# A change to a kernel

A Trainium2 kernel in raw Bass. Each change is traced through the code before it is run; then its result is given, and at the end why.

## The inputs

From the reference program:

~~~python
kernel_name = 'mk_gnn_preln_d2_gnn_r8_0d58ae'
~~~

The reference program's inputs, by name, type and shape:

~~~text
x: float32 [12500, 128]
src: int32 [400000]
dst: int32 [400000]
edge_type_16: int32 [400000]
edge_weight: float32 [400000]
L1_gnn_weight: float32 [8, 128, 128]
L1_gnn_alpha: float32 [16, 8]
L1_gnn_bias: float32 [128]
L1_gnn_w_self: float32 [128, 128]
L1_gnn_ln_gamma: float32 [128]
L1_gnn_ln_beta: float32 [128]
~~~

## The kernel

This version passes the check below. Parts that the changes do not touch are left out, as marked.

~~~python
import numpy as np
import concourse.bass as bass
import concourse.mybir as mybir
from contextlib import ExitStack
F32 = mybir.dt.float32
BF16 = mybir.dt.bfloat16
I32 = mybir.dt.int32
U32 = mybir.dt.uint32
ALU = mybir.AluOpType
ACT = mybir.ActivationFunctionType
AX = mybir.AxisListType
def after(engine, sem, value):
    if not isinstance(value, int) or value > 0:
        engine.wait_ge(sem, value)
class Links:
    def __init__(self, engine, sem):
        self.engine, self.sem, self.base, self.at = engine, sem, 0, 0
    def inc(self, instruction):
        instruction.then_inc(self.sem, 1)
        self.at += 1
    def wait(self):
        self.engine.wait_ge(self.sem, self.base + self.at)
    def __call__(self, instruction):
        self.inc(instruction)
        self.wait()
# ... lines 26 to 28 left out
    tasks, last = [], {}
# ... lines 30 to 46 left out
def build(nc, x, src, dst, etype, ew, weight, alpha, bias, w_self, gamma, beta, out):
    P = 128
    N, D = x.shape
    E = src.shape[0]
    BASES = weight.shape[0]
    TYPES = alpha.shape[0]
    N_BLOCKS = -(-N // P)
    N_PAD = N_BLOCKS * P
    LAST_ROWS = N - (N_BLOCKS - 1) * P
    CHUNKS = E // P
    EXTRA = N_BLOCKS - 1
    UNROLL = 8
    LEAD, SUM_BANKS = 4, 3
    STEPS = CHUNKS + EXTRA
    SPANS = -(-STEPS // P)
    NATC = -(-CHUNKS // P)
    NATW = NATC * P
    WHOLE = CHUNKS // P
    REST = CHUNKS - WHOLE * P
    GB = 7
    GROUPS = N_BLOCKS // GB
    GW = GB * P
    RING = GROUPS // 2
    HW = D + 1
    EPS = 1e-5
    SORT = 4
    GC = SORT * P
    GS = GC + EXTRA
    FULL = WHOLE // SORT
    LC = CHUNKS - FULL * GC
    LS = LC + EXTRA
    L_STEPS = FULL * GS + LS
    G_SPANS, L_SPANS = -(-GS // P), -(-LS // P)
    SLOTS = 32
    ORDER = list(range(FULL - 1)) + [FULL, FULL - 1]
    BY_POOL = 11
    BEHIND = 4
    CREDIT = P
    HALF_SRC = N_BLOCKS // 2 * P
    PAD_KEY = float(np.array([8159 << 18], np.uint32).view(np.float32)[0])
    QT = 4
    LAG = EXTRA
    BIAS_AT = 400
    BATCH = 8
    EARLY = list(range(SLOTS + 4, SLOTS + 4 + 3 * 544, 3))
    FETCH_LEAD = 12
    BATCHES = len(EARLY) // BATCH
    STAGES = SLOTS // BATCH
    assert E % P == 0 and D == P and 0 < REST < P and GROUPS * GB == N_BLOCKS
# ... lines 96 to 104 left out
    def parts_of(t):
        return 5 if tasks[t][0] == "compare" else 2 if tasks[t][2] == 7 else 1
# ... lines 107 to 114 left out
    move_at, at = {}, 0
    for t in moves:
        earlier = [u for u in compares if u < t]
        at = max(slot_end[tasks[t][5]] + 7, slot_end[earlier[-3]] + 1, at + 4)
# ... lines 119 to 126 left out
        for part, at in enumerate((8, 12, 16, 20, 24)):
            turn_at[0, P * (m - 2) + at] = (part, 0, m)
    group_at, at = {}, table_at
    for g in range(FULL + 1):
        for part in range(4):
# ... lines 132 to 139 left out
    COUNTED = (0, 9, 12, GROUPS)
    c = ExitStack()
    with c:
        def sb(name, shape, dt=F32):
            return c.enter_context(nc.sbuf_tensor(name, shape, dt))
        def sem(name):
            return c.enter_context(nc.semaphore(name))
        def several(name, n):
            return [sem(f"{name}_{k}") for k in range(n)]
        def two(name):
            return several(name, 2)
        def dram(name, shape, dt=F32):
            return nc.dram_tensor(name, shape, dt, kind="Internal").ap()
        def sems(names):
            return [sem(n) for n in names.split()]
# ... lines 155 to 159 left out
        base = sb("base", [P, 2 * NATW + N_BLOCKS * HW + HW])
        kw, Y = base[:, 0:2 * NATW], base[:, 2 * NATW:2 * NATW + N_BLOCKS * HW]
        Y_FIRST = 2 * NATW + N_BLOCKS * HW
        rings = sb("rings", [P, SLOTS * HW])
        ring3 = rings[:, :].rearrange("p (s f) -> p s f", f=HW)
# ... lines 165 to 204 left out
        ends = [sb(f"ends_{k}", [1, NATW // 4], I32) for k in range(2)]
        wself, rows = base[:, Y_FIRST:Y_FIRST + D], sb("rows", [P, 3, D])
        alph = sb("alph", [P, TYPES * BASES])
        bns, mv = sb("bns", [P, 2, GB, 6]), sb("mv", [P, 2, GB, 2])
        rstd, nmr = sb("rstd", [P, 2, GB]), sb("nmr", [P, 2, GB])
        O = sb("O", [P, UNROLL, P])
        opener = sb("opener", [P, 4], U32)
        held = sb("held", [P, 2, 2 * P])
        wmat = work[:, 0:TYPES * D].rearrange("p (t f) -> p t f", f=D)
        wb = work[:, 2048:2048 + BASES * D].rearrange("p (b f) -> p b f", f=D)
        src_a = work[:, 3072:3584]
        key_v, key_n = (work[:, 3584 + k * 512:4096 + k * 512].bitcast(I32) for k in range(2))
        key_f = work[:, 4608:5120]
# ... lines 218 to 223 left out
        SUMS, AHEAD = 6, 3
        x1 = [walk[:, a:a + GW].rearrange("p (b f) -> p b f", f=P)
              for a in [k * GW for k in range(3)] + [NATW + k * GW for k in range(3)]]
        xin = [a.rearrange("p (b f) -> p b f", f=P) for a in
               (work[:, 8 * GW:9 * GW], wgts[:, 2048:2048 + GW], work[:, 6144:6144 + GW])]
        typed = [work[:, 2048:4096], work[:, 4096:6144], wgts[:, 0:2048]]
        h_tr = held[:, :, 0:P]
        HALF = GROUPS // 2
# ... lines 232 to 237 left out
        bank = [c.enter_context(nc.psum_tensor(f"bank{k}", [P, 512], F32)) for k in range(8)]
        load, small_loaded = [sem(f"load{k}") for k in range(5)], sem("small_loaded")
        iotas_made, zero_made, consts_ready, edges_ready = sems("iotas_made zero_made consts_ready edges_ready")
# ... lines 241 to 250 left out
        XS, RS = 4, 3
# ... lines 252 to 256 left out
        rows_gathered = several("rows_gathered", SLOTS)
        landed, slot_free = several("landed", 3), several("slot_free", 3)
        onehot_ready, step_summed, y_added = (several(n, 3) for n in ("onehot_ready", "step_summed", "y_added"))
# ... lines 260 to 266 left out
        ht_made, ht_copied, typed_made, typed_by_act, typed_by_dve, products_done, self_added = \
            sems("ht_made ht_copied typed_made typed_by_act typed_by_dve products_done self_added")
        typed_stored, sums_stored = several("typed_stored", 3), several("sums_stored", 3)
        y_zeroed, ones_set, blocks_stored, piece_ready = sems("y_zeroed ones_set blocks_stored piece_ready")
        early_stored = several("early_stored", STAGES)
# ... lines 272 to 274 left out
        def rows_of(t, g, n=GB):
            return t[g * GW:g * GW + n * P, :].rearrange("(b p) f -> p b f", p=P)
        def y_group(g):
            return Y[:, g * (GB * HW):(g + 1) * (GB * HW)].rearrange("p (b f) -> p b f", f=HW)
        def flat(a, p):
            return a[:, pieces[p][0] * P:(pieces[p][-1] + 1) * P]
        def halves(a, p, d):
            y = d if d < 7 else d - 7
            v = flat(a, p).rearrange("p (n two s) -> p n two s", two=2, s=1 << y)
            return v[:, :, 0, :], v[:, :, 1, :]
        def like(a, p, d):
            y = d if d < 7 else d - 7
            n = len(pieces[p]) * P // 2
            return a[:, 0:n].rearrange("p (n s) -> p n s", s=1 << y)
        def node_group(g):
            return (g + GROUPS // 2) % GROUPS
        def rows_out(queue, g):
            n = node_group(g)
            if n == GROUPS - 1:
                queue.dma_start(rows_of(out, n, GB - 1), sums[g][:, 0:GB - 1, :]).then_inc(out_stored, 16)
                queue.dma_start(out[(N_BLOCKS - 1) * P:N, :], sums[g][0:LAST_ROWS, GB - 1, :]).then_inc(out_stored, 16)
            else:
                queue.dma_start(rows_of(out, n), sums[g]).then_inc(out_stored, 16)
        def group(g):
            return len(pieces[g]), (GC if g < FULL else LC), (GS if g < FULL else LS), g * GC, g * GS
        early_at = {n: r for r, n in enumerate(EARLY)}
        at_piece = {g: (sum(LC if h == FULL else GC for h in ORDER[:k]), sum(LS if h == FULL else GS for h in ORDER[:k]))
                    for k, g in enumerate(ORDER)}
        OPENERS = 9
        filled, landing_of, staging_of = [16 if k < OPENERS else 0 for k in range(SLOTS)], [{}, {}, {}], {}
        for p in range(3):
            if p == 2:
                for r in range(len(EARLY)):
                    filled[r % SLOTS] += 16
                    staging_of[r] = filled[r % SLOTS]
            for n in range(CHUNKS):
                if p < 2 or n not in early_at:
                    filled[n % SLOTS] += 16
                    landing_of[p][n] = filled[n % SLOTS]
        def piece_of(n):
            return next(g for g in reversed(ORDER) if n >= at_piece[g][0])
        def key_unit(u):
            cols = slice(2 * u * P, min(2 * u + 2, NATC) * P)
            return slice(0, P if 2 * u < WHOLE else REST), cols
        def first_step(p, n):
            if p < 2:
                return n
            first, step = at_piece[piece_of(n)]
            return step + n - first
        def column(p, n):
            return n if p < 2 else piece_of(n) * GC + n - at_piece[piece_of(n)][0]
        def span_number(p, g, m):
            return m if p == 0 else SPANS + g * G_SPANS + m
        def span_sources(p, g, m):
            tiles = NATC if p == 0 else len(pieces[g])
            return [(k, m - k) for k in range(2) if 0 <= m - k < tiles]
        @block.sync
        def _(sp):
            def tiles_in(to, of, loaded):
                full = WHOLE * P
                sp.dma_start(to[0:REST, full:NATW], of[full * P:E].rearrange("(p e) -> p e", e=P)).then_inc(loaded, 16)
                sp.dma_start(to[:, 0:full].rearrange("p (t e) -> p t e", e=P),
                             of[0:full * P].rearrange("(t p e) -> p t e", p=P, e=P)).then_inc(loaded, 16)
            def x_in(g):
                k = g % XS
                after(sp, x_used, g - XS + 1)
                if g == GROUPS - 1:
                    sp.dma_start(grp[k][:, 0:GB - 1, :], rows_of(x, g, GB - 1)).then_inc(x_or_early_loaded[k], 16)
                    sp.dma_start(grp[k][0:LAST_ROWS, GB - 1, :], x[(N_BLOCKS - 1) * P:N, :]).then_inc(x_or_early_loaded[k], 16)
                else:
                    sp.dma_start(grp[k], rows_of(x, g)).then_inc(x_or_early_loaded[k], 16)
# ... lines 346 to 352 left out
            sp.dma_start(alph[:, :], alpha.rearrange("t b -> (t b)").partition_broadcast(P)).then_inc(small_loaded, 16)
            sp.dma_start(wself, w_self).then_inc(small_loaded, 16)
            for k, v in enumerate((gamma, beta, bias)):
                sp.dma_start(rows[:, k, :], v.partition_broadcast(P)).then_inc(small_loaded, 16)
# ... lines 357 to 363 left out
            def relay(p):
# ... lines 365 to 367 left out
                for n in range(CHUNKS + BEHIND):
                    if n < CHUNKS:
                        if n in landing_of[p]:
                            sp.wait_ge(rows_gathered[n % SLOTS], landing_of[p][n])
                        else:
                            r = early_at[n]
# ... lines 374 to 383 left out
                    if 0 <= m < CHUNKS - SLOTS and (m % 2 or m == CHUNKS - SLOTS - 1):
# ... lines 385 to 389 left out
                        blk = (word >> (7 * (at % 4))) & (P - 1) if at % 4 else word & (P - 1)
                        sp.wait_ge(step_summed[p], blk + (first_step(p, m) + 1))
                        sp.sem_inc(slot_free[p], 1 + m % 2)
            for p in range(2):
# ... lines 394 to 407 left out
            for k in range(BATCHES):
                h = k % STAGES * BATCH
                for r in range(k * BATCH, (k + 1) * BATCH):
                    sp.wait_ge(rows_gathered[r % SLOTS], staging_of[r])
                sp.dma_start(early_d[k * BATCH * P:(k + 1) * BATCH * P, :].rearrange("(q p) f -> p q f", p=P),
                             ring3[:, h:h + BATCH, 0:D]).then_inc(early_stored[k % STAGES], 16)
            for k in range(STAGES):
                sp.wait_ge(early_stored[k], 16 * ((BATCHES - k + STAGES - 1) // STAGES))
            sp.wait_ge(row_loaded, 32)
            for k in range(3):
                sp.wait_ge(sums_stored[k], 16 * ((GROUPS - k + 2) // 3))
            sp.wait_ge(blocks_stored, N_BLOCKS)
            relay(2)
            for g in range(GROUPS):
# ... lines 422 to 425 left out
        def _(pool):
            def rows_at(ap):
                return bass.IndirectOffsetOnAxis(ap=ap, axis=0)
            dst_rows = dst.rearrange("(c e) -> c e", e=P)
            pool.iota(iota_i, pattern=[[1, P]], base=0, channel_multiplier=0).then_inc(iotas_made, 1)
            pool.iota(part_i[:, :], pattern=[[0, 1]], base=0, channel_multiplier=1).then_inc(iotas_made, 1)
            pool.iota(node_i, pattern=[[P, N_BLOCKS]], base=0, channel_multiplier=1).then_inc(iotas_made, 1)
            pool.memset(zero[:, :], 0.0).then_inc(zero_made, 1)
            def open_queue(slot, k, parts, of):
                pool.indirect_dma_start(ring3[0:parts, slot, 0:of.shape[1]], None, of,
                                        rows_at(opener[0:parts, k:k + 1]), bounds_check=N - 1, oob_is_err=False) \
                    .then_inc(rows_gathered[slot], 16)
            for k, first in enumerate((0, N - P // 2, N)):
                pool.iota(opener[:, k:k + 1], pattern=[[0, 1]], base=first, channel_multiplier=1) \
                    .then_inc(iotas_made, 1)
            pool.wait_ge(iotas_made, 6)
            for slot, k in enumerate((0, 1, 2, 2, 1, 0)):
                open_queue(slot, k, P, x)
            open_queue(6, 0, P // 2, x)
            open_queue(7, 0, P // 4, x)
            open_queue(8, 0, P, x.rearrange("n (k f) -> (n k) f", k=2))
            for slot in range(OPENERS):
                pool.wait_ge(rows_gathered[slot], 16)
            pool.wait_ge(chunk_ready, 1)
            for g in range(GROUPS):
                h = g % 3
                after(pool, rows_counted, g - 2)
                for b in range(GB):
                    pool.indirect_dma_start(drow[:, h, b, :], None, dst_rows,
                                            rows_at(chunk_u[:, g * GB + b:g * GB + b + 1])) \
                        .then_inc(dst_rows_loaded[h], 16)
            for p in range(2):
# ... lines 458 to 463 left out
                if p == 0:
                    pool.wait_ge(edges_copied, -(-NATC // 4))
                for n in range(CHUNKS):
                    after(pool, slot_free[p], n - SLOTS + 1)
                    pool.indirect_dma_start(ring3[:, n % SLOTS, 0:D], None, tabs_d[p], rows_at(src_t[:, n:n + 1])) \
                        .then_inc(rows_gathered[n % SLOTS], 16)
            pool.wait_ge(step_summed[1], STEPS)
            pool.memset(ring3[:, :, D:HW], 1.0).then_inc(ones_set, 1)
            need = [pool.value_load(dst[(g + 1) * GC * P - 1:(g + 1) * GC * P].unsqueeze(0))
                    .with_bounds(min_val=0, max_val=N - 1) for g in range(piece_of(EARLY[-1]) + 1)]
            pool.wait_ge(ones_set, 1)
            for r, n in enumerate(EARLY):
                k, g = r // BATCH, piece_of(n)
                if r == 0 or piece_of(EARLY[r - 1]) != g:
                    pool.wait_ge(blocks_stored, ((need[g] >> 7) & (P - 1)) + 1)
                    pool.sem_inc(piece_ready, 1)
                if r % BATCH == 0:
                    after(pool, early_stored[k % STAGES], 16 * (k // STAGES))
                pool.indirect_dma_start(ring3[:, r % SLOTS, 0:D].bitcast(I32), None, typed_d,
                                        rows_at(idx_s[:, column(2, n):column(2, n) + 1])) \
                    .then_inc(rows_gathered[r % SLOTS], 16)
            for n in range(CHUNKS):
                if n < SLOTS and n % BATCH == 0:
                    k = n // BATCH
                    pool.wait_ge(early_stored[k], 16 * ((BATCHES - k + STAGES - 1) // STAGES))
                if n == SLOTS:
                    pool.wait_ge(blocks_stored, N_BLOCKS)
                if n in early_at:
                    continue
                after(pool, slot_free[2], n - SLOTS + 1)
                pool.indirect_dma_start(ring3[:, n % SLOTS, 0:D].bitcast(I32), None, typed_d,
                                        rows_at(idx_s[:, column(2, n):column(2, n) + 1])) \
                    .then_inc(rows_gathered[n % SLOTS], 16)
            for g in range(BY_POOL):
                pool.wait_ge(scaled_rows, g + 1)
# ... lines 499 to 502 left out
        def _(pe):
# ... lines 504 to 509 left out
            pe.matmul(bank[3][:, 0:N_BLOCKS], upto, hist, start=True, stop=False)
            pe.matmul(bank[3][:, 0:N_BLOCKS], ones_sq[:, :], cumx, start=False, stop=True).then_inc(cum_made, 1)
            pe.transpose(bank[4][0:NATC, 0:P], first_f[:, 2, :], ident[:, :]).then_inc(ends_turned, 1)
            pe.wait_ge(src_cast, 1)
# ... lines 514 to 520 left out
            for k in range(len(COUNTED) - 1):
                a, b = COUNTED[k] * GB, COUNTED[k + 1] * GB
                pe.wait_ge(upto_ready, k + 1)
                pe.matmul(bank[2][:, a:b], shift, upto_n[:, a:b], start=True, stop=False)
                pe.matmul(bank[2][:, a:b], wrap, upto_x[:, a:b], start=False, stop=True).then_inc(before_made, 1)
            pe.matmul(bank[3][0:EXTRA, 0:1], upto_n[:, 0:EXTRA], last_p[:, :], start=True, stop=True) \
                .then_inc(before_made, 1)
            def key_move(p):
                a, b = pieces[p][0], pieces[p][-1] + 1
                pe.wait_ge(keys_made, p + 1)
                pe.wait_ge(load[3], 32)
                after(pe, moved, p)
                for of, to, made in ((nat_s, bank[6], moved_k), (nat_w, bank[7], moved_w)):
                    for j in range(a, b):
                        w = P if j < WHOLE else REST
                        tr = pe.transpose(to[:, (j - a) * P:(j - a) * P + w], of[0:w, j * P:(j + 1) * P],
                                          ident[0:w, 0:w])
                    tr.then_inc(made, 1)
            def move(t, which):
                p, before = tasks[t][1], tasks[t][5]
                a, to, made = (keys, bank[6], moved_k) if which == 0 else (wgts, bank[7], moved_w)
                if which == 0:
                    pe.wait_ge(tasks_done, before + 1)
                after(pe, moved, n_pieces + nth_move[t])
                v = flat(a, p)
                for q in range(len(pieces[p])):
                    tr = pe.transpose(to[:, q * P:(q + 1) * P], v[:, q * P:(q + 1) * P], ident[:, :])
                tr.then_inc(made, 1)
# ... lines 549 to 565 left out
            def turn_part(p, part, g, m):
# ... lines 567 to 574 left out
                elif part == 3:
# ... lines 576 to 585 left out
                    mm.then_inc(rel_made, 1)
            def step(p, s, word_at, landing, o, to, width):
                shift = 7 * (word_at % 4)
                if word_at % 4 == 0:
                    word[0] = pe.value_load(words[p // 2][0:1, word_at // 4:word_at // 4 + 1]) \
                        .with_bounds(min_val=0, max_val=(1 << 28) - 1)
                left = (word[0] >> shift) & (P - 1) if shift else word[0] & (P - 1)
                due = left + (landing + 1 - N_BLOCKS + CREDIT)
                slot = (due + (-CREDIT - 1) % SLOTS) % SLOTS
                if s == 0 or p == 2 and s % 2 == 0:
                    pe.wait_ge(onehot_ready[p], min(s + 2, STEPS if p < 2 else L_STEPS))
                elif s % 2 == 0:
                    pe.wait_ge(y_added[p], s - 1)
                pe.wait_ge(landed[p], due)
                pe.matmul(to[:, 0:width], O[:, o, :], rings[:, bass.ds(slot * HW, width)],
                          start=True, stop=True).then_inc(step_summed[p], 1)
            word = [None]
            pe.wait_ge(dst_ready, 1)
# ... lines 604 to 623 left out
            def transposed(b):
                pe.wait_ge(h_written[1], b + 1)
                after(pe, ht_copied, b - 1)
                pe.transpose(bank[b % 2][:, 0:P], Y[:, b * HW:b * HW + D], ident[:, :]).then_inc(ht_made, 1)
            pe.wait_ge(wmat_made, 1)
            pe.wait_ge(span_done, span_number(1, FULL, L_SPANS))
            pe.wait_ge(small_loaded, 80)
            def edge_step(i):
                s = CHUNKS + i
                if s < STEPS:
                    pe.wait_ge(y_added[1], s - 1 if i < LAG else s)
                    step(1, s, s, s, s % LEAD, bank[6 + (i % 2 if i < LAG else 0)], D)
            for i in range(LAG):
                edge_step(i)
            for b in range(N_BLOCKS):
                edge_step(LAG + b)
                if b == 0:
                    transposed(0)
                if b + 1 < N_BLOCKS:
                    transposed(b + 1)
                pe.wait_ge(ht_copied, b + 1)
                for q in range(QT):
                    if b:
                        pe.wait_ge(typed_by_act if q % 2 == 0 else typed_by_dve, 2 * (b - 1) + q // 2 + 1)
                    pe.matmul(bank[2 + q][:, :], h_tr[:, b % 2, :],
                              wmat[:, q * QT:(q + 1) * QT, :].rearrange("p t f -> p (t f)"),
                              start=True, stop=True).then_inc(typed_made, 1)
                if b == 0:
                    pe.wait_ge(y_added[1], STEPS)
                after(pe, self_added, b)
                pe.matmul(bank[7][:, 0:D], h_tr[:, b % 2, :], wself, start=True, stop=True) \
                    .then_inc(products_done, 1)
            pe.wait_ge(ones_set, 1)
            s, base_n = 0, 0
            for g in ORDER:
                tiles, chunks, steps, _, _ = group(g)
                for j in range(steps):
                    step(2, s, g * G_SPANS * P + j, base_n + j, s % UNROLL, bank[s % UNROLL], HW)
# ... lines 662 to 664 left out
        def _(act):
            def root(asked, given, n, a):
                act.wait_ge(asked, n)
                act.activation(a, a, ACT.Sqrt).then_inc(given, 1)
            def roots(phase, g):
                root(var_ready[phase], root_ready[phase], g + 1, rstd[:, g % 2, :])
            def normalised(phase, g, of):
                act.wait_ge(scales_ready[phase], g + 1)
                for b in range(GB):
                    t = act.activation(y_group(g)[:, b, 0:D], of[:, b, :], ACT.Relu,
                                       bias=nmr[:, g % 2, b:b + 1], scale=rstd[:, g % 2, b:b + 1])
                t.then_inc(h_written[phase], 1)
            act.wait_ge(load[1], 32)
            act.copy(nat_s[0:REST, WHOLE * P:NATW], nat_s[0:REST, WHOLE * P:NATW].bitcast(I32))
            act.copy(nat_s[:, 0:WHOLE * P], nat_s[:, 0:WHOLE * P].bitcast(I32)).then_inc(src_cast, 1)
            def src_copied(n):
                a = n * 4 * P
                w = min(4 * P, CHUNKS - a)
                act.wait_ge(edges_transposed, n + 1)
                act.copy(src_t[:, a:a + w], bank[n % 2][:, 0:w]).then_inc(edges_copied, 1)
            for g in range(GROUPS):
                roots(0, g)
# ... lines 687 to 691 left out
            def key_moved(p):
                a, w = pieces[p][0] * P, min(len(pieces[p]) * P, CHUNKS - pieces[p][0] * P)
                act.wait_ge(moved_k, p + 1)
                act.copy(keys[:, a:a + w], bank[6][:, 0:w])
                act.wait_ge(moved_w, p + 1)
                act.copy(wgts[:, a:a + w], bank[7][:, 0:w]).then_inc(moved, 1)
            act.wait_ge(pads_set, 2)
            for p in range(n_pieces):
                key_moved(p)
            def moved_back(t):
                p = tasks[t][1]
                w = len(pieces[p]) * P
                act.wait_ge(moved_k, n_pieces + nth_move[t] + 1)
                act.copy(flat(keys, p), bank[6][:, 0:w])
                act.wait_ge(moved_w, n_pieces + nth_move[t] + 1)
                act.copy(flat(wgts, p), bank[7][:, 0:w]).then_inc(moved, 1)
            def stage_task(t):
# ... lines 709 to 711 left out
                if kind == "compare":
# ... lines 713 to 719 left out
                    act.copy(like(bank[4 + m % 2], p, d), halves(keys, p, d)[1])
                    act.copy(like(held[:, m % 2, :], p, d), halves(wgts, p, d)[0]).then_inc(staged, 1)
            tables_out = 0
            for t in range(n_tasks):
# ... lines 724 to 731 left out
            act.dma_start(ends[1][:, :].rearrange("o (t c) -> o t c", c=P // 4), end_w[:, :]).then_inc(row_loaded, 16)
            def turned(b):
                act.wait_ge(ht_made, b + 1)
                after(act, products_done, b - 1)
                act.copy(h_tr[:, b % 2, :], bank[b % 2][:, 0:P]).then_inc(ht_copied, 1)
            def block_normalised(b):
                g, i = b // GB, b % GB
                if i == 0:
                    act.wait_ge(scales_ready[1], g + 1)
                act.activation(y_group(g)[:, i, 0:D], x1[g % SUMS][:, i, :], ACT.Relu, bias=nmr[:, g % 2, i:i + 1],
                               scale=rstd[:, g % 2, i:i + 1]).then_inc(h_written[1], 1)
            def res_in(g):
                after(act, res1_ready, g - AHEAD + 1)
                act.dma_start(xin[g % AHEAD], rows_of(xres[0], g)).then_inc(res0_loaded[g % AHEAD], 16)
            def typed_out(b):
                act.wait_ge(typed_by_act, 2 * b + 2)
                act.wait_ge(typed_by_dve, 2 * b + 2)
                act.dma_start(typed_d[b * P * TYPES:(b + 1) * P * TYPES, :].rearrange("(p t) f -> p (t f)", t=TYPES),
                              typed[b % 3].bitcast(I32)).then_inc(typed_stored[b % 3], 16)
            def sums_out(g):
                act.wait_ge(self_added, GB * (g + 1))
                after(act, sums_stored[g % 3], 16 * (g // 3))
                act.dma_start(rows_of(xres[1], g), x1[g % SUMS]).then_inc(sums_stored[g % 3], 16)
            for k in range(RS):
                act.wait_ge(res0_stored[k], 16 * ((GROUPS - k + RS - 1) // RS))
            act.wait_ge(span_done, span_number(1, FULL, L_SPANS))
            act.wait_ge(row_loaded, 32)
            for g in range(AHEAD):
                res_in(g)
            roots(1, 0)
            res_in(AHEAD)
            for i in range(GB):
                block_normalised(i)
            roots(1, 1)
            res_in(AHEAD + 1)
            turned(0)
            for b in range(N_BLOCKS):
                g = b // GB
                if b + 1 < N_BLOCKS:
                    turned(b + 1)
                if b + GB < N_BLOCKS:
                    block_normalised(b + GB)
                if b % GB == 3 and g + 2 < GROUPS:
                    roots(1, g + 2)
                if b % GB == GB - 1:
                    act.copy(Y[:, g * GB * HW:(g + 1) * GB * HW], zero[:, 0:1].to_broadcast([P, GB * HW])) \
                        .then_inc(y_zeroed, 1)
                if b >= 3:
                    act.wait_ge(typed_stored[b % 3], 16 * (b // 3))
                    act.sem_inc(blocks_stored, 1)
                for q in (0, 2):
                    act.wait_ge(typed_made, QT * b + q + 1)
                    act.copy(typed[b % 3][:, q * 512:(q + 1) * 512], bank[2 + q][:, :]).then_inc(typed_by_act, 1)
                    if q == 0 and b:
                        typed_out(b - 1)
                    if q == 0 and g and b % GB == 1:
                        sums_out(g - 1)
                if b % GB == 3 and g + AHEAD + 2 < GROUPS:
                    res_in(g + AHEAD + 2)
            typed_out(N_BLOCKS - 1)
            sums_out(GROUPS - 1)
            for b in range(N_BLOCKS - 3, N_BLOCKS):
                act.wait_ge(typed_stored[b % 3], 16 * (b // 3 + 1))
                act.sem_inc(blocks_stored, 1)
            for g in range(GROUPS):
# ... lines 797 to 804 left out
        def _(dve):
            link = Links(dve, dve_done)
            def wide(a, n=P):
                return a.unsqueeze(len(a.shape)).to_broadcast([*a.shape, n])
            rest = slice(WHOLE * P, NATW)
            link(dve.memset(dst_a[:, rest].bitcast(I32), -1))
            dve.sem_inc(pads_set, 1)
            dve.wait_ge(iotas_made, 3)
            link.inc(dve.tensor_copy(node_f[:, :], node_i))
            link.inc(dve.tensor_copy(iota_f[:, :], iota_i))
# ... lines 815 to 838 left out
            def bins(n):
                return iota_f[:, 0:n].unsqueeze(1).to_broadcast([P, NATC, n])
# ... lines 841 to 886 left out
            def count_rows(g):
                h = g % 3
                dve.wait_ge(dst_rows_loaded[h], 16 * GB * (g // 3 + 1))
                link(dve.tensor_tensor(cmp, drow[:, h, :, :], wide(node_f[:, g * GB:(g + 1) * GB]), ALU.is_le))
                link(dve.tensor_reduce(count[:, g * GB:(g + 1) * GB], cmp, AX.X, ALU.add))
                dve.sem_inc(rows_counted, 1)
            def statistics(phase, g, of, width):
                k = g % 2
                for b in range(GB):
                    t = dve.bn_stats(bns[:, k, b, :], of[:, b, 0:width])
                link(t)
                for b in range(GB):
                    t = dve.bn_aggr(mv[:, k, b, :], bns[:, k, b, :])
                link(t)
            def variances(phase, g):
                k = g % 2
                link(dve.tensor_scalar(rstd[:, k, :], mv[:, k, :, 1], EPS, None, ALU.add))
                dve.sem_inc(var_ready[phase], 1)
            def scales(phase, g):
                k = g % 2
                dve.wait_ge(root_ready[phase], g + 1)
                link(dve.reciprocal(rstd[:, k, :], rstd[:, k, :]))
                link(dve.scalar_tensor_tensor(nmr[:, k, :], mv[:, k, :, 0], -1.0, rstd[:, k, :], ALU.mult, ALU.mult))
                dve.sem_inc(scales_ready[phase], 1)
            def moments(g):
                k = g % XS
                if g == GROUPS - 1:
                    dve.wait_ge(x_or_early_loaded[k], 16 * (g // XS) + 32)
                else:
                    dve.wait_ge(x_or_early_loaded[k], 16 * (g // XS + 1))
                after(dve, h_written[0], g - 1)
                statistics(0, g, grp[k], D)
                variances(0, g)
            def residual(g):
                dve.wait_ge(h_written[0], g + 1)
                after(dve, res0_stored[g % RS], 16 * (g // RS))
                link(dve.scalar_tensor_tensor(grp[XS + g % RS], y_group(g)[:, :, 0:D], 1.0 / 3.0, grp[g % XS],
                                              ALU.mult, ALU.add))
                dve.sem_inc(x_used, 1)
                dve.sem_inc(res0_ready, 1)
# ... lines 927 to 954 left out
            def table(p, scale, first=0, end=GROUPS):
                for g in range(first, end):
                    after(dve, table_stored[g % RING], 16 * (2 * p + g // RING))
                    dve.tensor_tensor(grp[g % RING], y_group(g)[:, :, 0:D],
                                      wide(scale[:, g * GB:(g + 1) * GB]), ALU.mult).then_inc(table_ready[p], 1)
# ... lines 960 to 1123 left out
            def ends_part(s):
                if s == ends_at + 8:
                    dve.wait_ge(ends_turned, 2)
                    pack_ends(1, bank[3][0:NATC, 0:P])
            def block_at(p, word_at, width):
                shift = 7 * (word_at % 4)
                if word_at % 4 == 0:
                    word[0] = dve.value_load(words[p // 2][0:1, word_at // 4:word_at // 4 + 1]) \
                        .with_bounds(min_val=0, max_val=(1 << 28) - 1)
                left = (word[0] >> shift) & (P - 1) if shift else word[0] & (P - 1)
                return base[:, bass.ds(left * -HW + Y_FIRST, width)]
# ... lines 1135 to 1138 left out
            for p in range(2):
                def onehot(s):
                    dve.tensor_scalar(O[:, s % LEAD, :], iota_f[:, :], rel_t[:, s:s + 1], None, ALU.is_equal) \
                        .then_inc(onehot_ready[p], 1)
                for s in range(LEAD):
                    onehot(s)
                def y_step(s, of):
                    y = block_at(p, s, D)
                    after(dve, y_added[p], s)
                    dve.tensor_tensor(y, y, of[:, 0:D], ALU.add).wait_op(step_summed[p], s + 1, "sem-ge") \
                        .then_inc(y_added[p], 1)
                    if s + LEAD < STEPS:
                        onehot(s + LEAD)
# ... lines 1152 to 1168 left out
                if p == 0:
                    dve.wait_ge(y_added[p], STEPS)
                    table(1, dinv2, GROUPS - 1, GROUPS)
            def second_norm(g, part):
                v = x1[g % SUMS]
                if part == 0:
                    dve.wait_ge(y_added[1], min(CHUNKS + GB * (g + 1), STEPS))
                    dve.wait_ge(res0_loaded[g % AHEAD], 16 * (g // AHEAD + 1))
                    if g >= SUMS:
                        dve.wait_ge(sums_stored[(g - SUMS) % 3], 16 * ((g - SUMS) // 3 + 1))
                    for i in range(GB):
                        t = dve.scalar_tensor_tensor(v[:, i, :], y_group(g)[:, i, 0:D],
                                                     dinv3[:, g * GB + i:g * GB + i + 1], xin[g % AHEAD][:, i, :],
                                                     ALU.mult, ALU.add)
                    link(t)
                    dve.sem_inc(res1_ready, 1)
                elif part == 1:
                    after(dve, h_written[1], GB * (g - 1))
                    statistics(1, g, v, D)
                elif part == 2:
                    variances(1, g)
                elif part == 4:
                    scales(1, g)
            def edge_step(i):
                if CHUNKS + i < STEPS:
                    y_step(CHUNKS + i, bank[6 + (i % 2 if i < LAG else 0)])
            for i in range(LAG):
                edge_step(i)
                if i >= LAG - 2 * GB:
                    second_norm((i - LAG + 2 * GB) // GB, (i - LAG) % GB)
            for b in range(N_BLOCKS):
                g = b // GB
                edge_step(LAG + b)
                if g + 2 < GROUPS:
                    second_norm(g + 2, b % GB)
                after(dve, typed_stored[b % 3], 16 * (b // 3))
                for q in (1, 3):
                    dve.wait_ge(typed_made, QT * b + q + 1)
                    dve.tensor_copy(typed[b % 3][:, q * 512:(q + 1) * 512], bank[2 + q][:, :]).then_inc(typed_by_dve, 1)
                dve.wait_ge(products_done, b + 1)
                v = x1[g % SUMS][:, b % GB, :]
                dve.tensor_tensor(v, v, bank[7][:, 0:D], ALU.add).then_inc(self_added, 1)
            dve.wait_ge(y_zeroed, GROUPS)
            at_step = [group(g)[4] + j for g in ORDER for j in range(group(g)[2])]
            def weighted(s):
                n = at_step[s]
                dve.tensor_scalar(O[:, s % UNROLL, :], iota_f[:, :], rel_s[:, n:n + 1], w_s[:, n:n + 1],
                                  ALU.is_equal, ALU.mult).then_inc(onehot_ready[2], 1)
# ... lines 1217 to 1240 left out
            def last_norm(b):
                link.wait()
                for g in range(GROUPS):
                    if 0 <= b - GB * (g + 1) - 1 < 10:
                        last_scales(g, b - GB * (g + 1) - 1)
                if 1 <= b <= N_BLOCKS:
                    link.inc(dve.bn_aggr(last_mv[:, b - 1, :], last_bns[:, b - 1, :]))
                if b < N_BLOCKS:
                    link.inc(dve.bn_stats(last_bns[:, b, :], Y_blocks[:, b, 0:D]))
# ... lines 1250 to 1252 left out
            for g in ORDER:
                for j in range(group(g)[2]):
                    y = block_at(2, g * G_SPANS * P + j, HW)
                    after(dve, y_added[2], s)
                    dve.tensor_tensor(y, y, bank[s % UNROLL][:, 0:HW], ALU.add) \
                        .wait_op(step_summed[2], s + 1, "sem-ge").then_inc(y_added[2], 1)
                    if s + UNROLL < L_STEPS:
                        weighted(s + UNROLL)
# ... lines 1261 to 1271 left out
            def row_sum(g):
                y = y_group(g)[:, :, 0:D]
                if g < BY_POOL:
                    dve.wait_ge(gamma_done, g + 1)
                else:
                    dve.wait_ge(scaled_rows, g + 1)
                    link(dve.tensor_tensor(y, y, rows[:, 0, :].unsqueeze(1).to_broadcast([P, GB, D]), ALU.mult))
                dve.tensor_tensor(sums[g], sums[g], y, ALU.add).then_inc(out_by_dve, 1)
# ... lines 1280 to 1287 left out
_INS = ["x", "src", "dst", "edge_type_16", "edge_weight", "L1_gnn_weight", "L1_gnn_alpha", "L1_gnn_bias",
        "L1_gnn_w_self", "L1_gnn_ln_gamma", "L1_gnn_ln_beta"]
def kernel(**inputs):
# ... lines 1291 to 1294 left out
    for name in _INS:
        a = np.ascontiguousarray(inputs[name])
        arrays[f"in_{name}"] = a
        args.append(nc.dram_tensor(f"in_{name}", a.shape, mybir.dt.from_np(a.dtype), kind="ExternalInput").ap())
    x = args[0]
    o = nc.dram_tensor("out_0", x.shape, F32, kind="ExternalOutput").ap()
# ... lines 1301 to 1304 left out
~~~

## The check

Each version is built for the chip and then run in the instruction-level simulator with its race detector on. The run must end, and the outputs must be finite and agree with the reference within bounds. A version can fail by a data race, a semaphore race, a deadlock, NaN or inf, wrong values, a read of memory that it has not written, or a refusal by the build. The simulator fills memory that was never written with NaN and refuses most reads of bytes that still belong to an earlier tile.

## Change 1, to the kernel above

~~~diff
--- before.py
+++ after.py
@@ -86,6 +86,8 @@
     PAD_KEY = float(np.array([8159 << 18], np.uint32).view(np.float32)[0])
     QT = 4
     LAG = EXTRA
+    AHEAD_BLOCKS, AHEAD_AT, AHEAD_EVERY = 3, 18, 16
+    NORM_AT = (8, 66, 76)
     BIAS_AT = 400
     BATCH = 8
     EARLY = list(range(SLOTS + 4, SLOTS + 4 + 3 * 544, 3))
@@ -208,7 +210,6 @@
         bns, mv = sb("bns", [P, 2, GB, 6]), sb("mv", [P, 2, GB, 2])
         rstd, nmr = sb("rstd", [P, 2, GB]), sb("nmr", [P, 2, GB])
         O = sb("O", [P, UNROLL, P])
-        opener = sb("opener", [P, 4], U32)
         held = sb("held", [P, 2, 2 * P])
         wmat = work[:, 0:TYPES * D].rearrange("p (t f) -> p t f", f=D)
         wb = work[:, 2048:2048 + BASES * D].rearrange("p (b f) -> p b f", f=D)
@@ -300,8 +301,7 @@
         early_at = {n: r for r, n in enumerate(EARLY)}
         at_piece = {g: (sum(LC if h == FULL else GC for h in ORDER[:k]), sum(LS if h == FULL else GS for h in ORDER[:k]))
                     for k, g in enumerate(ORDER)}
-        OPENERS = 9
-        filled, landing_of, staging_of = [16 if k < OPENERS else 0 for k in range(SLOTS)], [{}, {}, {}], {}
+        filled, landing_of, staging_of = [0] * SLOTS, [{}, {}, {}], {}
         for p in range(3):
             if p == 2:
                 for r in range(len(EARLY)):
@@ -325,6 +325,9 @@
             return n if p < 2 else piece_of(n) * GC + n - at_piece[piece_of(n)][0]
         def span_number(p, g, m):
             return m if p == 0 else SPANS + g * G_SPANS + m
+        norm_ahead = {at + part: (g, part) for g, at in enumerate(NORM_AT) for part in range(GB if g < 2 else AHEAD_BLOCKS)}
+        def self_of(b):
+            return bank[b % 2][:, P:2 * P]
         def span_sources(p, g, m):
             tiles = NATC if p == 0 else len(pieces[g])
             return [(k, m - k) for k in range(2) if 0 <= m - k < tiles]
@@ -431,21 +434,9 @@
             pool.iota(part_i[:, :], pattern=[[0, 1]], base=0, channel_multiplier=1).then_inc(iotas_made, 1)
             pool.iota(node_i, pattern=[[P, N_BLOCKS]], base=0, channel_multiplier=1).then_inc(iotas_made, 1)
             pool.memset(zero[:, :], 0.0).then_inc(zero_made, 1)
-            def open_queue(slot, k, parts, of):
-                pool.indirect_dma_start(ring3[0:parts, slot, 0:of.shape[1]], None, of,
-                                        rows_at(opener[0:parts, k:k + 1]), bounds_check=N - 1, oob_is_err=False) \
-                    .then_inc(rows_gathered[slot], 16)
-            for k, first in enumerate((0, N - P // 2, N)):
-                pool.iota(opener[:, k:k + 1], pattern=[[0, 1]], base=first, channel_multiplier=1) \
-                    .then_inc(iotas_made, 1)
-            pool.wait_ge(iotas_made, 6)
-            for slot, k in enumerate((0, 1, 2, 2, 1, 0)):
-                open_queue(slot, k, P, x)
-            open_queue(6, 0, P // 2, x)
-            open_queue(7, 0, P // 4, x)
-            open_queue(8, 0, P, x.rearrange("n (k f) -> (n k) f", k=2))
-            for slot in range(OPENERS):
-                pool.wait_ge(rows_gathered[slot], 16)
+            pool.memset(ring3[:, :, D:HW], 1.0).then_inc(ones_set, 1)
+            need = [pool.value_load(dst[(g + 1) * GC * P - 1:(g + 1) * GC * P].unsqueeze(0))
+                    .with_bounds(min_val=0, max_val=N - 1) for g in range(piece_of(EARLY[-1]) + 1)]
             pool.wait_ge(chunk_ready, 1)
             for g in range(GROUPS):
                 h = g % 3
@@ -467,18 +458,16 @@
                     after(pool, slot_free[p], n - SLOTS + 1)
                     pool.indirect_dma_start(ring3[:, n % SLOTS, 0:D], None, tabs_d[p], rows_at(src_t[:, n:n + 1])) \
                         .then_inc(rows_gathered[n % SLOTS], 16)
-            pool.wait_ge(step_summed[1], STEPS)
-            pool.memset(ring3[:, :, D:HW], 1.0).then_inc(ones_set, 1)
-            need = [pool.value_load(dst[(g + 1) * GC * P - 1:(g + 1) * GC * P].unsqueeze(0))
-                    .with_bounds(min_val=0, max_val=N - 1) for g in range(piece_of(EARLY[-1]) + 1)]
-            pool.wait_ge(ones_set, 1)
             for r, n in enumerate(EARLY):
                 k, g = r // BATCH, piece_of(n)
                 if r == 0 or piece_of(EARLY[r - 1]) != g:
                     pool.wait_ge(blocks_stored, ((need[g] >> 7) & (P - 1)) + 1)
                     pool.sem_inc(piece_ready, 1)
-                if r % BATCH == 0:
-                    after(pool, early_stored[k % STAGES], 16 * (k // STAGES))
+                if r < SLOTS:
+                    last = CHUNKS - 1 - (CHUNKS - 1 - r) % SLOTS
+                    pool.wait_ge(step_summed[1], last + EXTRA + 1)
+                elif r % BATCH == 0:
+                    pool.wait_ge(early_stored[k % STAGES], 16 * (k // STAGES))
                 pool.indirect_dma_start(ring3[:, r % SLOTS, 0:D].bitcast(I32), None, typed_d,
                                         rows_at(idx_s[:, column(2, n):column(2, n) + 1])) \
                     .then_inc(rows_gathered[r % SLOTS], 16)
@@ -631,28 +620,36 @@
             def edge_step(i):
                 s = CHUNKS + i
                 if s < STEPS:
-                    pe.wait_ge(y_added[1], s - 1 if i < LAG else s)
-                    step(1, s, s, s, s % LEAD, bank[6 + (i % 2 if i < LAG else 0)], D)
+                    pe.wait_ge(y_added[1], s - 1)
+                    step(1, s, s, s, s % LEAD, bank[6 + i % 2], D)
+            def typed_product(b, q):
+                if q == 0:
+                    pe.wait_ge(ht_copied, b + 1)
+                if b:
+                    pe.wait_ge(typed_by_act if q % 2 == 0 else typed_by_dve, 2 * (b - 1) + q // 2 + 1)
+                pe.matmul(bank[2 + q][:, :], h_tr[:, b % 2, :],
+                          wmat[:, q * QT:(q + 1) * QT, :].rearrange("p t f -> p (t f)"),
+                          start=True, stop=True).then_inc(typed_made, 1)
+            def self_product(b):
+                after(pe, self_added, b)
+                pe.matmul(self_of(b), h_tr[:, b % 2, :], wself, start=True, stop=True).then_inc(products_done, 1)
             for i in range(LAG):
                 edge_step(i)
-            for b in range(N_BLOCKS):
-                edge_step(LAG + b)
-                if b == 0:
-                    transposed(0)
+                b, k = divmod(i - AHEAD_AT, AHEAD_EVERY)
+                if 0 <= b < AHEAD_BLOCKS:
+                    if k == 0:
+                        transposed(b)
+                    elif k % 2 == 0 and k // 2 <= QT:
+                        typed_product(b, k // 2 - 1)
+                    elif k == 2 * QT + 2:
+                        self_product(b)
+            transposed(AHEAD_BLOCKS)
+            for b in range(AHEAD_BLOCKS, N_BLOCKS):
                 if b + 1 < N_BLOCKS:
                     transposed(b + 1)
-                pe.wait_ge(ht_copied, b + 1)
                 for q in range(QT):
-                    if b:
-                        pe.wait_ge(typed_by_act if q % 2 == 0 else typed_by_dve, 2 * (b - 1) + q // 2 + 1)
-                    pe.matmul(bank[2 + q][:, :], h_tr[:, b % 2, :],
-                              wmat[:, q * QT:(q + 1) * QT, :].rearrange("p t f -> p (t f)"),
-                              start=True, stop=True).then_inc(typed_made, 1)
-                if b == 0:
-                    pe.wait_ge(y_added[1], STEPS)
-                after(pe, self_added, b)
-                pe.matmul(bank[7][:, 0:D], h_tr[:, b % 2, :], wself, start=True, stop=True) \
-                    .then_inc(products_done, 1)
+                    typed_product(b, q)
+                self_product(b)
             pe.wait_ge(ones_set, 1)
             s, base_n = 0, 0
             for g in ORDER:
@@ -762,10 +759,21 @@
             res_in(AHEAD)
             for i in range(GB):
                 block_normalised(i)
+            for b in range(AHEAD_BLOCKS):
+                turned(b)
+                for q in (0, 2):
+                    act.wait_ge(typed_made, QT * b + q + 1)
+                    act.copy(typed[b % 3][:, q * 512:(q + 1) * 512], bank[2 + q][:, :]).then_inc(typed_by_act, 1)
+                typed_out(b)
+            for b in range(AHEAD_BLOCKS):
+                act.wait_ge(typed_stored[b % 3], 16 * (b // 3 + 1))
+                act.sem_inc(blocks_stored, 1)
             roots(1, 1)
             res_in(AHEAD + 1)
-            turned(0)
-            for b in range(N_BLOCKS):
+            for b in range(AHEAD_BLOCKS):
+                block_normalised(b + GB)
+            turned(AHEAD_BLOCKS)
+            for b in range(AHEAD_BLOCKS, N_BLOCKS):
                 g = b // GB
                 if b + 1 < N_BLOCKS:
                     turned(b + 1)
@@ -776,13 +784,13 @@
                 if b % GB == GB - 1:
                     act.copy(Y[:, g * GB * HW:(g + 1) * GB * HW], zero[:, 0:1].to_broadcast([P, GB * HW])) \
                         .then_inc(y_zeroed, 1)
-                if b >= 3:
-                    act.wait_ge(typed_stored[b % 3], 16 * (b // 3))
+                act.wait_ge(typed_stored[b % 3], 16 * (b // 3))
+                if b >= AHEAD_BLOCKS + 3:
                     act.sem_inc(blocks_stored, 1)
                 for q in (0, 2):
                     act.wait_ge(typed_made, QT * b + q + 1)
                     act.copy(typed[b % 3][:, q * 512:(q + 1) * 512], bank[2 + q][:, :]).then_inc(typed_by_act, 1)
-                    if q == 0 and b:
+                    if q == 0 and b > AHEAD_BLOCKS:
                         typed_out(b - 1)
                     if q == 0 and g and b % GB == 1:
                         sums_out(g - 1)
@@ -1190,24 +1198,32 @@
                 elif part == 4:
                     scales(1, g)
             def edge_step(i):
-                if CHUNKS + i < STEPS:
-                    y_step(CHUNKS + i, bank[6 + (i % 2 if i < LAG else 0)])
+                y_step(CHUNKS + i, bank[6 + i % 2])
+            def typed_copy(b, q):
+                dve.wait_ge(typed_made, QT * b + q + 1)
+                dve.tensor_copy(typed[b % 3][:, q * 512:(q + 1) * 512], bank[2 + q][:, :]).then_inc(typed_by_dve, 1)
+            def self_sum(b):
+                dve.wait_ge(products_done, b + 1)
+                v = x1[b // GB % SUMS][:, b % GB, :]
+                dve.tensor_tensor(v, v, self_of(b), ALU.add).then_inc(self_added, 1)
             for i in range(LAG):
                 edge_step(i)
-                if i >= LAG - 2 * GB:
-                    second_norm((i - LAG + 2 * GB) // GB, (i - LAG) % GB)
-            for b in range(N_BLOCKS):
+                if i in norm_ahead:
+                    second_norm(*norm_ahead[i])
+                b, k = divmod(i - AHEAD_AT, AHEAD_EVERY)
+                if 0 <= b < AHEAD_BLOCKS:
+                    if k in (5, 9):
+                        typed_copy(b, k // 2 - 1)
+                    elif k == 2 * QT + 4:
+                        self_sum(b)
+            for b in range(AHEAD_BLOCKS, N_BLOCKS):
                 g = b // GB
-                edge_step(LAG + b)
                 if g + 2 < GROUPS:
                     second_norm(g + 2, b % GB)
                 after(dve, typed_stored[b % 3], 16 * (b // 3))
                 for q in (1, 3):
-                    dve.wait_ge(typed_made, QT * b + q + 1)
-                    dve.tensor_copy(typed[b % 3][:, q * 512:(q + 1) * 512], bank[2 + q][:, :]).then_inc(typed_by_dve, 1)
-                dve.wait_ge(products_done, b + 1)
-                v = x1[g % SUMS][:, b % GB, :]
-                dve.tensor_tensor(v, v, bank[7][:, 0:D], ALU.add).then_inc(self_added, 1)
+                    typed_copy(b, q)
+                self_sum(b)
             dve.wait_ge(y_zeroed, GROUPS)
             at_step = [group(g)[4] + j for g in ORDER for j in range(group(g)[2])]
             def weighted(s):
~~~

### Trace

1. The hunks in order.
- New constants `AHEAD_BLOCKS, AHEAD_AT, AHEAD_EVERY = 3, 18, 16` and `NORM_AT = (8, 66, 76)`.
- The SBUF tensor `opener` is removed.
- `filled` starts at 0 for all 32 slots.
- New `norm_ahead`; new `self_of(b)` = `bank[b % 2][:, P:2 * P]`.
- Pool: the opener gathers, three iotas and their waits go; the `ring3[:, :, D:HW]` memset and the `need` loads move to the start.
- Pool: `step_summed[1] >= STEPS` and `ones_set` waits go; a per-slot wait on `step_summed[1]` is added for r < 32.
- PE: edge steps use banks 6 and 7; blocks 0 to 2 are interleaved into the LAG loop; the self product moves from `bank[7]` to `self_of(b)`.
- ACT: blocks 0 to 2 are handled before `roots(1, 1)`; the main loop starts at b = 3; the `blocks_stored` conditions shift.
- DVE: `typed_copy` and `self_sum` are split out; norm parts follow `norm_ahead`; the main loop starts at b = 3.

2. The openers. Each put 16 on `rows_gathered[slot]`, and `filled` counted them; both go together. The wait `iotas_made, 6` goes with them, and the printed DVE wait needs only 3, which the three remaining iotas give. `landing_of` and `staging_of` stay consistent with the increments.

3. The moved memset. It writes column 128 of each 129-wide slot. Gathers write `0:D`, and steps of p = 0, 1 read width `D`. Only p = 2 reads width `HW`, behind `pe.wait_ge(ones_set, 1)`, so the reader is ordered after the writer. The `need` loads read the input `dst`, which nothing writes. How `value_load` holds registers over that longer span is builder behaviour, on which the Trainium skill does not say.

4. The early gathers. For r < 32, `last` is the final chunk n with n % 32 = r. In `step`, `due = left + landing + 1 - N_BLOCKS + CREDIT` and the slot is (due − CREDIT − 1) mod 32, so the chunk read is `s + left - N_BLOCKS`. With `Y_FIRST - left * HW` as the block address, left runs from N_BLOCKS (block 0) down to 1. Chunk n is therefore read at step n + blk with blk ≤ EXTRA, and the count `last + EXTRA + 1` covers its last possible reader. For r ≡ CHUNKS − 1 the value is CHUNKS + EXTRA = STEPS, which is reachable. For r ≥ 32, `early_stored` waits 16·(k // 4) ≥ 16, as `after` gave before.

5. `blocks_stored` counts. The ahead part gives 3. The main loop increments for b = 6 to N_BLOCKS − 1, each for block b − 3, so N_BLOCKS − 6 increments for blocks 3 to N_BLOCKS − 4. The tail gives 3. The total is N_BLOCKS, in block order. At b = 3, `typed_stored[0] >= 16` was met by `typed_out(0)`.

6. The LAG loop by hand (i, then k within the block).
- PE: `transposed(0)` at i = 18; typed products at i = 20, 22, 24, 26; `self_product(0)` at 28. Block 1 takes 34 to 44, block 2 takes 50 to 60.
- DVE: norm group 0 parts at i = 8 to 14 (`scales` at 12); `typed_copy` q = 1 at 23, q = 3 at 27; `self_sum(0)` at 30; group 1 at 66 to 72; group 2 parts 0 to 2 at 76 to 78.
- DVE at i = 23 needs `typed_made >= 2`, which PE issues at i = 22. PE step i needs `y_added[1] >= s - 1`, that is DVE step i − 2, so PE may run ahead and no cycle forms.
- The main loop at b = 3 calls `second_norm(2, 3)`, then part 4 at b = 4, continuing group 2. ACT's `roots(1, 2)` at b = 3 has its `var_ready` from i = 78.
- N_BLOCKS is a multiple of 7 with `COUNTED` reaching past group 12, so LAG ≥ 90 and all these indices lie inside the loop.

7. Is group 0 of `Y` final at i = 8? Part 0 waits `y_added[1] >= CHUNKS + 7`. Block blk's last step is at most CHUNKS − 1 + blk, so blocks 0 to 6 end at step CHUNKS + 5. `h_written[1]` orders the later ACT writes, and later steps address higher blocks, given the `words` built in lines left out. Group 2 at i = 76 waits `h_written[1] >= 7`, already met.

8. PSUM banks 0 and 1 in the ahead part. For b = 0: the transpose writes `bank[0][:, 0:128]`; `turned(0)` reads it after `ht_made`; `typed_product(0, 0)` waits `ht_copied >= 1`; `self_product(0)` then writes `bank[0][:, 128:256]`; `self_sum(0)` reads after `products_done >= 1`. `transposed(2)` at i = 50 follows an edge step that waited for DVE step 48, and that follows `self_sum(0)` at i = 30 on the DVE queue, which the Trainium skill, "PSUM — Partial Sum Buffer", states is strict FIFO. That access closes. `transposed(3)` after the loop stands far behind `self_sum(1)` at i = 46.

9. The same banks in the main loop. PE in trip b issues `transposed(b + 1)`, which writes `bank[(b + 1) % 2][:, 0:128]`. DVE's `self_sum(b - 1)` reads `self_of(b - 1)`, which is `bank[(b - 1) % 2][:, 128:256]`, the same bank on all 128 partitions. Does anything order them?
- The waits in `transposed` are `pe.wait_ge(h_written[1], b + 1)` and `after(pe, ht_copied, b - 1)`. Both come from ACT.
- Trip b = 4, first case: PE ends trip 3 with `self_product(3)` into `bank[1]`, having waited `self_added >= 3`, which is `self_sum(2)`. Its next instruction is `transposed(5)` into `bank[1]`, needing `h_written[1] >= 6` (met since the first seven `block_normalised` calls) and `ht_copied >= 4` (met before `typed_product(3, 0)`).
- DVE's `self_sum(3)` waits `products_done >= 4`, raised by `self_product(3)`, and reads `bank[1][:, 128:256]`.
- PE's first wait on `self_added >= 4` is in `self_product(4)`, after the transpose. The `typed_by_dve` waits of trip 4 also come after it.

So the PE write of `transposed(5)` and the DVE read of `self_sum(3)` are both released by the same matmul, with no semaphore between them. The same page states that two engines on one bank × quadrant collide even at disjoint columns, and that PSUM is guarded by bank, not by address. In the earlier version the self product lived in `bank[7]`, apart from the transposes.

10. A second pair. `turned(5)` reads `bank[1][:, 0:128]` after `ht_made >= 6` and `products_done >= 4`; neither follows `self_sum(3)`. That is an ACT read against a DVE read of one bank, unordered as well. Both pairs recur at every trip up to b = N_BLOCKS − 2.

11. Remaining places. The transpose clears written-bits but not data, and each matmul has `start=True, stop=True`, so values in `self_of` are not altered by it. Edge steps alternate banks 6 and 7 under `y_added[1] >= s - 1`. Whether `typed` and `x1` regions are free at the earlier times depends partly on layouts left out; ACT's ahead work stands behind `span_done` and `row_loaded`.

12. Weighing. Semaphore totals match and no wait cycle was found. The unordered pair on `bank[1]`, `transposed(5)` against `self_sum(3)`, exists on every schedule, and the two accesses start at nearly the same moment. The forecast is a failure by PSUM bank conflict at trip b = 4 of the main loop, with the ACT and DVE pair behind it.

Verdict before the run: it fails with a data race (chance of passing: 12 in 100).

### Result

The version failed with a data race.

~~~text
PsumBankConflict: PSUM bank conflict (core 0): DVE READ(bank1) and the earlier PE WRITE(bank1) both use PSUM bank 1, partitions 0-31, and nothing orders them: the earlier instruction is PE instruction #7789 and engine DVE is only synchronized with PE instructions through #7788.
Prior Instruction I-220394 :  PE Matmult wait:S[ht_copied]>=4 out=[dt.float32@bank1_set:[[512, 128], [1, 128]]] in=[dt.float32@ident_set:[[128, 128], [1, 128]], dt.float32@base_set+7045:[[19171, 128], [1, 128]]] start_tensor_calc=True stop_tensor_calc=True is_transpose=True tile_size=(128, 128) tile_position=(0, 0)  update:S[ht_made]++1
Current Instruction I-404064 : DVE TensorTensor wait:S[products_done]>=4 out=[dt.float32@walk_set+384:[[6528, 128], [1, 128]]] in=[dt.float32@walk_set+384:[[6528, 128], [1, 128]], dt.float32@bank1_set+128:[[512, 128], [1, 128]]] op=AluOpType.add  update:S[self_added]++1
~~~

## Trying a fix

Step 9 found this: PE #7789, a transpose waiting `ht_copied` >= 4, is `transposed(5)`; the DVE add reading `bank1_set+128` behind `products_done` >= 4 is `self_sum(3)`. The transpose lacks a `self_added` wait, which also covers step 10's `turned(5)`, because that read follows `ht_made`.

~~~diff
--- before.py
+++ after.py
@@ -614,4 +614,5 @@
                 pe.wait_ge(h_written[1], b + 1)
                 after(pe, ht_copied, b - 1)
+                after(pe, self_added, b - 1)
                 pe.transpose(bank[b % 2][:, 0:P], Y[:, b * HW:b * HW + D], ident[:, :]).then_inc(ht_made, 1)
             pe.wait_ge(wmat_made, 1)
~~~

`transposed(b)` now follows `self_sum(b - 2)`, the last reader of `bank[b % 2]`; for b = 5 it waits `self_added` >= 4. That sum needs only products and copies issued in earlier trips, so no cycle is seen and no count changes. The remaining risk is a hidden fault: the early `ring3` memset, or the early use of `walk`, `typed` and `work`, whose layouts are partly left out. Chance of passing: 82 in 100.

The patched version passed the check.

The run confirms that the wait orders the reported pair and that no later fault appears; the patched version was not run on a chip. It cures the fault. The try named too few needs for the sum: on the DVE queue `self_sum(b - 2)` also stands behind the waits of `second_norm`, on roots and loads that come through ACT; the run ended, so these close no cycle. In the main loop `transposed(b + 1)` gives up its overlap with `self_sum(b - 1)`. In the ahead part `self_product` already waits for as much. The same wait could stand before the `transposed(b + 1)` call. The pair of step 10 was not reported; the wait covers it by the code.

## Why change 1 failed

The deciding rule comes from the Trainium skill, "PSUM — Partial Sum Buffer": two engines on one bank × quadrant, with nothing that orders their two accesses, can collide even at disjoint columns. The kernel before the change kept the self product in `bank[7]`, away from the transposes.

A chip would be harmed wherever the two accesses overlap: that page gives `PSUM_COLLISION`, status 1004, and mostly wrong data for the reader (not run).

The trace in hindsight. Step 9 decided it, naming the reported pair. Step 7 has two slips that do not touch the outcome: group 2's wait `h_written[1] >= 7` is in part 1, at i = 77, not at i = 76; and ACT's writes into `Y` are held by `scales_ready[1]`, while `h_written[1]` is raised by those writes and orders what comes after them. Step 8 closed `transposed(2)` and `transposed(3)` on DVE queue order and distance; firmer lines are `self_added >= 1` in `self_product(1)` and `self_added >= 2` in `self_product(2)`. Steps 4 and 7 rested on `words` built in left-out lines, step 2 on the printed `iotas_made` wait alone, and step 11 on unseen layouts. The patched version keeps that code and passed, which settles those doubts and the `need` loads for the simulator only.

To carry over. When a matmul result moves into spare columns of a PSUM bank already in use, list the accesses that different engines make to the same quadrants of that bank and find the chain of waits that orders each pair, including the next trip's PE write against the current trip's reader.
